# A change to a kernel

A Trainium2 kernel in Tile. Each change is traced through the code before it is run; then its result is given, and at the end why.

## The inputs

From the reference program:

~~~python
kernel_name = 'mk_adj_resnorm_d1_adj_256_054488'
def setup_inputs(seed: int = 0):
    np.random.seed(seed)
    _w = jnp.asarray
    def _rec_inputs():
        import jax
        import jax.numpy as jnp
        _gk = jax.random.key(seed)
        x = -7.109e-05 + 0.9999 * jax.random.normal(jax.random.fold_in(_gk, 1), (8, 2048, 256), jnp.float32)
        _a = jax.random.bernoulli(jax.random.fold_in(_gk, 2), 0.00390625, (2048, 2048))
        _a = jnp.logical_or(_a, jnp.swapaxes(_a, -1, -2))
        _a = jnp.logical_or(_a, jnp.eye(2048, dtype=bool))
        adj = _a.astype(jnp.int32)
        return x, adj
    x, adj = _rec_inputs()
    def _L0_gnn_setup():
        import jax, jax.numpy as jnp
        import numpy as np
        EPS = 1e-05
        def _layernorm(x, g, b):
            mu = jnp.mean(x, axis=-1, keepdims=True)
            var = jnp.mean(jnp.square(x - mu), axis=-1, keepdims=True)
            return (x - mu) * jax.lax.rsqrt(var + EPS) * g + b
        key = jax.random.key(seed)
        ks = jax.random.split(key, 8)
        F, N, C, H = (4096, 64, 256, 8)
        x = jax.random.normal(ks[0], (F, N, C), dtype=jnp.float32)
        adj = jax.random.randint(ks[1], (N, N), 0, 2, dtype=jnp.int32)
        adj = jnp.maximum(adj, jnp.eye(N, dtype=jnp.int32))
        s = 1.0 / np.sqrt(C)
        w_qkv = jax.random.normal(ks[2], (C, 3 * C), dtype=jnp.float32) * s
        w1 = jax.random.normal(ks[3], (C, C), dtype=jnp.float32) * s
        b1 = jnp.zeros((C,), dtype=jnp.float32)
        w2 = jax.random.normal(ks[4], (C, C), dtype=jnp.float32) * s
        b2 = jnp.zeros((C,), dtype=jnp.float32)
        ln1_g = jnp.ones((C,), jnp.float32)
        ln1_b = jnp.zeros((C,), jnp.float32)
        ln2_g = jnp.ones((C,), jnp.float32)
        ln2_b = jnp.zeros((C,), jnp.float32)
        return {'x': x, 'adj': adj, 'w_qkv': w_qkv, 'ln1_g': ln1_g, 'ln1_b': ln1_b, 'ln2_g': ln2_g, 'ln2_b': ln2_b, 'w1': w1, 'b1': b1, 'w2': w2, 'b2': b2}
    _L0_gnn_all = _L0_gnn_setup()
    _L0_gnn_in = {k: v for k, v in _L0_gnn_all.items() if k in ('w_qkv', 'ln1_g', 'ln1_b', 'ln2_g', 'ln2_b', 'w1', 'b1', 'w2', 'b2', )}
    del _L0_gnn_all
    return {
        "x": x,
        "adj": adj,
        "L0_gnn_w_qkv": _L0_gnn_in["w_qkv"],
        "L0_gnn_ln1_g": _L0_gnn_in["ln1_g"],
        "L0_gnn_ln1_b": _L0_gnn_in["ln1_b"],
        "L0_gnn_ln2_g": _L0_gnn_in["ln2_g"],
        "L0_gnn_ln2_b": _L0_gnn_in["ln2_b"],
        "L0_gnn_w1": _L0_gnn_in["w1"],
        "L0_gnn_b1": _L0_gnn_in["b1"],
        "L0_gnn_w2": _L0_gnn_in["w2"],
        "L0_gnn_b2": _L0_gnn_in["b2"],
    }
~~~

## The kernel

This version passes the check below. Parts that the changes do not touch are left out, as marked.

~~~python
import math
from collections import deque
from contextlib import ExitStack
import concourse.bass as bass
import concourse.tile as tile
from concourse import mybir
from concourse._compat import with_exitstack
from concourse.masks import make_identity
F32 = mybir.dt.float32
BF16 = mybir.dt.bfloat16
I32 = mybir.dt.int32
I8 = mybir.dt.int8
F8 = mybir.dt.float8e5
AF = mybir.ActivationFunctionType
ALU = mybir.AluOpType
AX = mybir.AxisListType
P = 128
H = 8
D = 32
CH = 512
EPS = 1e-5
SUM_MIN = 1e-25
SUM_MAX = 1e19
BANK, MORE, WAIT, TURNED, ROOM, INPUTS = -1, -2, -3, -4, -5, -10
STEP, UNIT, TURN, KEPT = 2200, 1024, 1400, 2200
MASKED = -57344.0
CODE = -5.0
BIG = 2.0 ** 64
LOWEST = -3.0e38
def stats(nc, small, t, mhalf):
    st = small.tile([P, nc.vector.BN_STATS_DIM], F32, name="st")
    nc.vector.bn_stats(st, t)
    mv = small.tile([P, nc.vector.BN_AGGR_DIM], F32, name="mv")
    nc.vector.bn_aggr(mv, st)
    rs = small.tile([P, 1], F32, name="rs")
    nc.gpsimd.tensor_scalar(rs, mv[:, 1:2], EPS, 1.0, op0=ALU.add, op1=ALU.mult)
    nc.gpsimd.tensor_tensor(rs, rs, mhalf, ALU.pow)
    return mv, rs
def in_columns(nc, out, lhsT, rhs, start, stop):
    for r in range(0, P, D):
        nc.tensor.matmul(out[r:r + D], lhsT[:, r:r + D], rhs, start=start, stop=stop)
def normalize(nc, dst, t, mv, rs):
    nc.vector.tensor_scalar(dst, t, mv[:, 0:1], rs, op0=ALU.subtract, op1=ALU.mult)
@with_exitstack
def fast_path(ctx, tc, cst, x, adj, out, RS):
    nc = tc.nc
    F, N, C = x.shape
    NCK, TPC, MB = N // CH, CH // P, N // P
    LD = 3
    dp = ctx.enter_context(tc.tile_pool(name="dp", bufs=1, space=bass.MemoryType.DRAM))
    mkp = ctx.enter_context(tc.tile_pool(name="mkp", bufs=MB // 2 + 1))
    ld = ctx.enter_context(tc.tile_pool(name="ld", bufs=LD))
    kp = ctx.enter_context(tc.tile_pool(name="kp", bufs=3 * NCK - 1))
    qp = ctx.enter_context(tc.tile_pool(name="qp", bufs=4))
    vp = ctx.enter_context(tc.tile_pool(name="vp", bufs=3 * NCK - 1))
    pp = ctx.enter_context(tc.tile_pool(name="pp", bufs=12))
    work = ctx.enter_context(tc.tile_pool(name="work", bufs=1))
    yp = ctx.enter_context(tc.tile_pool(name="yp", bufs=2))
    op = ctx.enter_context(tc.tile_pool(name="op", bufs=1))
    small = ctx.enter_context(tc.tile_pool(name="small", bufs=4))
    ps_s = [ctx.enter_context(tc.tile_pool(name=f"ps_s{i}", bufs=1, space=bass.MemoryType.PSUM)) for i in range(3)]
    ps_x = [ctx.enter_context(tc.tile_pool(name=f"ps_x{i}", bufs=1, space=bass.MemoryType.PSUM)) for i in range(2)]
    ctx.enter_context(tc.manual_schedule())
    ident, identb, wqkv, w1s, w2s = cst["ident"], cst["identb"], cst["wqkv"], cst["w1s"], cst["w2s"]
    state = {"pair": 0, "side": None, "turn": 0, "turned": False, "holder": None, "tails": 0, "credit": 0}
    def columns(out, lhsT, rhs, start, stop):
        state["credit"] -= 4 * out.shape[-1]
        in_columns(nc, out, lhsT, rhs, start, stop)
    def transposes(ps, src, ident=ident):
        state["credit"] -= TURN
        for j, s in enumerate(src):
            nc.tensor.transpose(ps[:, j * P:(j + 1) * P], s, ident)
    def score_pair():
        i = state["pair"]
        state["pair"] = (i + 1) % 3
        return ps_s[i].tile([P, 2, CH], F32, name=f"s{i}")
    def bank(dt=F32):
        shape = [P, CH] if dt == F32 else [P, 2, CH]
        if state["side"] is not None:
            i = 1 - state["side"]
            return ps_x[i].tile(shape, dt, name=f"x{i}")
        i = state["turn"]
        state["turn"] = (i + 1) % 5
        pool = ps_s[i] if i < 3 else ps_x[i - 3]
        return pool.tile(shape, dt, name=f"s{i}" if i < 3 else f"x{i - 3}")
    live = [None] * LD
    def take(shape, dt):
        live.pop(0)
        live.append(ld.tile(shape, dt, name="in"))
        return live[-1]
    def give(t):
        live[:] = [None if u is t else u for u in live]
    MD = dp.tile([NCK, MB // 2, P, 2 * CH // 4], I32, name="md")
    MK = {}
    def words(mask):
        return mask.rearrange("p b q -> p (b q)").bitcast(I32)
    def mask_piece(t, qc, k):
        MK[t, qc, k] = mkp.tile([P, 2, CH], F8, name="mask")
        return MK[t, qc, k]
    def mask_blocks(qc, mc, cv, to=None):
        for half in range(2):
            yield BANK
# ... lines 103 to 114 left out
    def load_mask(f, qc, k):
        nc.sync.dma_start(words(mask_piece(f, qc, k)), MD[qc, k])
    QT, KT, V, XT = {}, {}, {}, {}
    XD = [dp.tile([NCK, P, 2, CH], F32, name=f"xd{f}") for f in range(F)]
    def queries(f, c, xT):
        for g in range(2):
            yield from channels(QT, qp, "qT", (f, c, g), xT, g * P)
    def turn_rows(xc, xT):
        for a in range(2):
            yield BANK
            ps = bank()
            transposes(ps, [xc[:, j, a * P:(a + 1) * P] for j in range(TPC)])
            nc.scalar.copy(xT[:, a, :], ps)
    def turn(f, c):
        yield INPUTS - 2
        xc, xT = take([P, TPC, C], F32), take([P, 2, CH], F32)
        nc.sync.dma_start(xc, x[f, c * CH:(c + 1) * CH, :].rearrange("(j p) c -> p j c", p=P))
        yield 5
        yield from turn_rows(xc, xT)
        give(xc)
        yield 1
        nc.sync.dma_start(XD[f][c], xT)
        XT[f, c] = xT
        give(xT)
    def channels(store, pool, name, key, xT, k0):
        yield BANK
        ps = bank()
        for a in range(2):
            if a:
                yield MORE
            columns(ps, wqkv[:, a, k0:k0 + P], xT[:, a, :], start=(a == 0), stop=(a == 1))
        store[key] = pool.tile([P, CH], F32, name=name)
        nc.scalar.copy(store[key], ps)
    def reload(f, c):
        while (f, c) not in XT:
            yield 1
        yield INPUTS - 1
        xT = take([P, 2, CH], F32)
        nc.sync.dma_start(xT, XD[f][c])
        yield 5
        return xT
    def project(f, c, g, xT=None):
        if xT is None:
            xT = yield from reload(f, c)
            while len(KT) < (2 * f + g) * NCK + c:
                yield 1
        yield from channels(KT, kp, "kT", (f, c, g), xT, C + g * P)
        yield BANK
        ps = bank()
        for j in range(TPC):
            if j:
                yield MORE
            for a in range(2):
                columns(ps[:, j * P:(j + 1) * P], xT[:, a, j * P:(j + 1) * P],
                        wqkv[:, a, 2 * C + g * P:2 * C + (g + 1) * P], start=(a == 0), stop=(a == 1))
        v = vp.tile([P, TPC, P], F32, name="v")
        nc.scalar.copy(v, ps.rearrange("p (j c) -> p j c", c=P))
        V[f, c, g] = v
        give(xT)
    PT, O, OT, RC, DT = {}, {}, {}, {}, {}
    def scores(item):
        f, qc, g, mb = item
        pt = PT[item] = pp.tile([P, 4, CH], F32, name="p")
        ps2 = [score_pair() for _ in range(2)]
        for half in (1, 0):
            for j in range(2):
                r = D * (2 * half + j)
                nc.tensor.matmul(ps2[half][:, j, :], KT[f, mb // TPC, g][r:r + D, (mb % TPC) * P:(mb % TPC + 1) * P],
                                 QT[f, qc, g][r:r + D, :], start=True, stop=True)
        for half, ps in enumerate(ps2):
            nc.vector.tensor_tensor(pt[:, 2 * half:2 * half + 2, :], ps,
                                    MK[f, qc, mb // 2][:, mb % 2, None, :].to_broadcast([P, 2, CH]), ALU.add)
    def exponentials(item):
        nc.scalar.activation(PT[item], PT[item], AF.Exp, scale=1.0 / math.sqrt(D))
    LAST = MB - 1
    def values(item):
        f, qc, g, mb = item
        grp = (f, qc, g)
        if mb == 0:
            i = state["side"]
            O[grp] = ps_x[i].tile([P, CH], F32, name=f"x{i}")
        for h in range(4):
            r = D * h
            nc.tensor.matmul(O[grp][r:r + D, :], V[f, mb // TPC, g][:, mb % TPC, r:r + D], PT[item][:, h, :],
                             start=(mb == 0), stop=(mb == LAST))
        if mb == LAST:
            OT[grp] = op.tile([P, CH], F32, name=f"oT{g}")
            nc.scalar.copy(OT[grp], O.pop(grp))
    POOLED = (0, 3, 6, 8, 10, 12, 14)
    MOVED = ((1, 4, 7, 11), (2, 5, 9, 13))
    ALONE = 15
    ENDED = MB - 5
    SUM = 4
    def add_up(item):
        f, qc, g, mb = item
        for chain in MOVED:
            if mb in chain[1:] and not ((f, qc, g) == items[-1][:3] and mb >= ENDED):
                nc.gpsimd.dma_start(PT[f, qc, g, chain[0]], PT.pop(item), accum_op=ALU.add)
        if mb in POOLED[1:] and not ((f, qc, g) == items[-1][:3] and mb >= ENDED):
            first = PT[f, qc, g, POOLED[0]]
            nc.gpsimd.tensor_tensor(first, first, PT.pop(item), ALU.add)
    def norm(t, per=1):
        mv = small.tile([P, TPC, nc.vector.BN_AGGR_DIM], F32, name="mv")
        for j in range(TPC):
            st = small.tile([P, nc.vector.BN_STATS_DIM], F32, name="st")
            nc.vector.bn_stats(st, t[:, j, :])
            nc.vector.bn_aggr(mv[:, j, :], st)
            if j % per == per - 1:
                yield 1
        rs = small.tile([P, TPC], F32, name="rs")
        nc.gpsimd.tensor_scalar(rs, mv[:, :, 1], EPS, 1.0, op0=ALU.add, op1=ALU.mult)
        nc.gpsimd.tensor_tensor(rs, rs, cst["mhalf"], ALU.pow)
        nb = small.tile([P, TPC], F32, name="nb")
        nc.gpsimd.tensor_tensor(nb, mv[:, :, 0], rs, ALU.mult)
        nc.gpsimd.tensor_scalar(nb, nb, -1.0, 1.0, op0=ALU.mult, op1=ALU.mult)
        yield 2
        for j in range(TPC):
            nc.scalar.activation(t[:, j, :], t[:, j, :], AF.Identity, bias=nb[:, j:j + 1], scale=rs[:, j:j + 1])
            if j % per == per - 1:
                yield 1
    def rows(v):
        return v[:, None, :].to_broadcast([P, TPC, C])
    def denominator(f, qc, g, ready):
        grp = (f, qc, g)
        blocks = [ALONE, MOVED[0][0], POOLED[0], MOVED[1][0]]
        late = {2: ready - 1, 3: ready}
        if (f, qc, g) == items[-1][:3]:
            blocks = [POOLED[0], 11, 12, MOVED[0][0], 13, 14, MOVED[1][0], 15]
            late = {n: len(items) - k for n, k in ((2, 2), (3, 1), (4, 1), (5, 0), (6, 0), (7, 0))}
        yield BANK
        ps = bank()
        for n, block in enumerate(blocks):
            if n:
                yield MORE
            while state["now"] < late.get(n, 0):
                yield WAIT
            term = PT.pop((f, qc, g, block))
            state["credit"] -= 4 * CH
            for h in range(4):
                r = D * h
                nc.tensor.matmul(ps[r:r + D, :], cst["halves"][:, g, :], term[:, h, :], start=(n == 0), stop=(n == len(blocks) - 1))
        if g == 0:
            DT[f, qc] = op.tile([P, CH], F32, name="dT")
            nc.scalar.copy(DT[f, qc], ps)
            return
        dT = DT.pop((f, qc))
        nc.vector.tensor_tensor(dT, ps, dT, ALU.add)
        yield 1
        yield BANK
        ps = bank()
        transposes(ps, [dT[:, j::TPC] for j in range(TPC)])
        rc = RC[f, qc] = op.tile([P, TPC, H], F32, name="rc")
        den = ps.rearrange("p (j c) -> p j c", c=P)[:, :, ::D // 2]
        nc.vector.reciprocal(rc, den)
        nc.vector.tensor_tensor(RS[:, 0], RS[:, 0], den, ALU.add)
        nc.vector.tensor_tensor(RS[:, 1], RS[:, 1], den, ALU.min)
        begin = items.index((f, qc, g, LAST)) + SUM + 2
        start(begin, outcome(f, qc) if (f, qc) != (F - 1, NCK - 1) else finish(f, qc), begin)
    def outcome(f, qc):
        yield ROOM
        state["tails"] += 1
        xin = x[f, qc * CH:(qc + 1) * CH, :].rearrange("(p j) c -> p j c", p=P)
        y = yp.tile([P, TPC, C], F32, name="y")
        yield from divide(f, qc, y)
        nc.gpsimd.dma_start(y, xin, accum_op=ALU.add)
        begin = items.index((f, qc, 1, LAST)) + SUM + 2
        if (f, qc) == (F - 1, NCK - 2):
            xb = take([P, TPC, C], F32)
            nc.sync.dma_start(xb, xin)
            start(begin + 8, tail(f, qc, y, xin, 2, xb), begin + 11)
        else:
            start(begin + 10, tail(f, qc, y, xin), begin + 26)
    def divide(f, qc, y):
        rc = RC.pop((f, qc))
        for gg in range(2):
            oT = OT.pop((f, qc, gg))
            yield BANK
            ps = bank()
            transposes(ps, [oT[:, j::TPC] for j in range(TPC)])
            nc.vector.tensor_tensor(y[:, :, gg * P:(gg + 1) * P].rearrange("p j (h d) -> p j h d", d=D),
                                    ps.rearrange("p (j h d) -> p j h d", h=4, d=D),
                                    rc[:, :, gg::2, None].to_broadcast([P, TPC, 4, D]), ALU.mult)
    def tail(f, qc, y, xin, per=1, xb=None):
        yield from norm(y, per)
        yield from feed_forward(y)
        if xb is not None:
            nc.gpsimd.tensor_tensor(xb, xb, rows(cst["be2r"]), ALU.add)
        yield 1
        z = y
        yield from norm(z, per)
        nc.gpsimd.tensor_tensor(z, z, rows(cst["g2r"]), ALU.mult)
        yield 1
        nc.gpsimd.tensor_tensor(z, z, rows(cst["be2r"]) if xb is None else xb, ALU.add)
        yield 1
        if xb is None:
            nc.gpsimd.dma_start(z, xin, accum_op=ALU.add)
            yield 7
        yield from norm(z, per)
        nc.sync.dma_start(out[f, qc * CH:(qc + 1) * CH, :].rearrange("(p j) c -> p j c", p=P), z)
        state["tails"] -= 1
    def half_stats(t):
        mv = small.tile([P, 2, nc.vector.BN_AGGR_DIM], F32, name="mv")
        for j in range(2):
            st = small.tile([P, nc.vector.BN_STATS_DIM], F32, name="st")
            nc.vector.bn_stats(st, t[:, j, :])
            nc.vector.bn_aggr(mv[:, j, :], st)
        rs = small.tile([P, 2], F32, name="rs")
        nc.gpsimd.tensor_scalar(rs, mv[:, :, 1], EPS, 1.0, op0=ALU.add, op1=ALU.mult)
        nc.gpsimd.tensor_tensor(rs, rs, cst["mhalf"][:, 0:2], ALU.pow)
        return mv, rs
    def half_norm(t, mv, rs):
        nb = small.tile([P, 2], F32, name="nb")
        nc.vector.scalar_tensor_tensor(nb, mv[:, :, 0], -1.0, rs, op0=ALU.mult, op1=ALU.mult)
        for j in range(2):
            nc.scalar.activation(t[:, j, :], t[:, j, :], AF.Identity, bias=nb[:, j:j + 1], scale=rs[:, j:j + 1])
    def half_rows(h, y, xr, xb, yT, hT, dst):
        own = slice(2 * h, 2 * h + 2)
        q = slice(2 * h * P, 2 * (h + 1) * P)
        y, xr, xb = y[:, own], xr[:, own], xb[:, own]
        def row2(v):
            return v[:, None, :].to_broadcast([P, 2, C])
        nc.vector.tensor_tensor(y, y, xr, ALU.add)
        if h:
            yield
        found = half_stats(y)
        yield
        half_norm(y, *found)
        nc.gpsimd.tensor_tensor(xr, y, row2(cst["g1r"]), ALU.mult)
        nc.gpsimd.tensor_tensor(xr, xr, row2(cst["be1b2r"]), ALU.add)
        yield
        ps = bank()
        transposes(ps, [y[:, j, a * P:(a + 1) * P] for a in range(2) for j in range(2)])
        for a in range(2):
            nc.scalar.activation(yT[:, a, q], ps[:, a * 2 * P:(a + 1) * 2 * P], AF.Identity,
                                 bias=cst["be1c"][:, a:a + 1], scale=cst["g1c"][:, a:a + 1])
        yield
        ps = bank()
        for d in range(2):
            for a in range(2):
                columns(ps[:, d * 2 * P:(d + 1) * 2 * P], w1s[:, a, d * P:(d + 1) * P], yT[:, a, q], start=(a == 0), stop=(a == 1))
            nc.scalar.activation(hT[:, d, q], ps[:, d * 2 * P:(d + 1) * 2 * P], AF.Relu, bias=cst["b1s"][:, d:d + 1], scale=1.0)
        yield
        ps = bank()
        for j in range(2):
            for d in range(2):
                columns(ps[:, j * C:(j + 1) * C], hT[:, d, (2 * h + j) * P:(2 * h + j + 1) * P], w2s[:, d, :],
                        start=(d == 0), stop=(d == 1))
        z = y
        nc.vector.tensor_tensor(z, ps.rearrange("p (b c) -> p b c", c=C), xr, ALU.add)
        found = half_stats(z)
        yield
        half_norm(z, *found)
        yield
        nc.vector.tensor_tensor(z, z, row2(cst["g2r"]), ALU.mult)
        nc.vector.tensor_tensor(z, z, xb, ALU.add)
        found = half_stats(z)
        yield
        half_norm(z, *found)
        nc.sync.dma_start(dst[:, own], z)
    def finish(f, qc):
        y = yp.tile([P, TPC, C], F32, name="y")
        xr, xb = state["rows"]
        yield from divide(f, qc, y)
        yT, hT = (work.tile([P, 2, CH], F32, name=n) for n in ("turned", "hT"))
        dst = out[f, qc * CH:(qc + 1) * CH, :].rearrange("(p j) c -> p j c", p=P)
        both = [half_rows(h, y, xr, xb, yT, hT, dst) for h in range(2)]
        while both:
            for e in list(both):
                if next(e, both) is both:
                    both.remove(e)
            yield 1
    def feed_forward(y):
        yield TURNED
        state["turned"] = True
        yT = work.tile([P, 2, CH], F32, name="turned")
        for a in range(2):
            yield BANK
            ps = bank()
            transposes(ps, [y[:, j, a * P:(a + 1) * P] for j in range(TPC)])
            nc.scalar.activation(yT[:, a, :], ps, AF.Identity, bias=cst["be1c"][:, a:a + 1], scale=cst["g1c"][:, a:a + 1])
        yield 1
        nc.gpsimd.tensor_tensor(y, y, rows(cst["g1r"]), ALU.mult)
        yield 1
        nc.gpsimd.tensor_tensor(y, y, rows(cst["be1b2r"]), ALU.add)
        hT = work.tile([P, 2, CH], F32, name="hT")
        for d in range(2):
            yield BANK
            ps = bank()
            for a in range(2):
                if a:
                    yield MORE
                columns(ps, w1s[:, a, d * P:(d + 1) * P], yT[:, a, :], start=(a == 0), stop=(a == 1))
            nc.scalar.activation(hT[:, d, :], ps, AF.Relu, bias=cst["b1s"][:, d:d + 1], scale=1.0)
        state["turned"] = False
        yield 1
        z = y
        for jj in range(0, TPC, 2):
            yield BANK
            ps = bank()
            for j in range(jj, jj + 2):
                if j > jj:
                    yield MORE
                for d in range(2):
                    columns(ps[:, (j - jj) * C:(j - jj + 1) * C], hT[:, d, j * P:(j + 1) * P], w2s[:, d, :],
                            start=(d == 0), stop=(d == 1))
            nc.vector.tensor_tensor(z[:, jj:jj + 2, :], ps.rearrange("p (b c) -> p b c", c=C), z[:, jj:jj + 2, :], ALU.add)
    fill = []
    def start(t, gen, due):
        fill.append([t, gen, 1, due])
        fill.sort(key=lambda e: e[3])
    def resume(e, t):
        e[2] = next(e[1], None)
        state["holder"] = e if e[2] in (MORE, WAIT) else None if state["holder"] is e else state["holder"]
        if e[2] is None:
            fill.remove(e)
        elif e[2] > 0:
            e[0] = t + e[2]
    def advance(t, finish=False):
        state["credit"] = min(max(state["credit"], 0) + STEP, KEPT)
        state["now"] = t
        free = not state["holder"]
        def more():
            if state["holder"] and state["holder"][2] == WAIT:
                return False
            due = [e[3] for e in fill if e[2] == BANK and e[0] <= t or e is state["holder"]]
            return finish or state["credit"] >= UNIT or min(due) <= t
        if state["holder"]:
            resume(state["holder"], t)
            while state["holder"] and more():
                resume(state["holder"], t)
        inputs = True
        for e in list(fill):
            while e[2] is not None and e[0] <= t and e is not state["holder"]:
                if e[2] == BANK:
                    if not free or not more():
                        break
                    free = False
                elif e[2] < INPUTS:
                    inputs = inputs and not any(u is not None for u in live[:INPUTS - e[2]])
                    if not inputs:
                        break
                elif e[2] == TURNED and state["turned"] or e[2] == ROOM and state["tails"] == 2:
                    break
                resume(e, t)
            while e is state["holder"] and more():
                resume(e, t)
    items = [(f, qc, g, mb) for f in range(F) for qc in range(NCK) for g in range(2) for mb in range(MB)]
    LEAD = 2
    FRAME = 2 * NCK * MB
    def ask(f, c):
        xT = yield from reload(f, c)
        yield from queries(f, c, xT)
        give(xT)
    NEXT = {1: [(turn, 0)], 2: [(ask, 1)], 20: [(turn, 1)], 34: [(ask, 2)], 40: [(project, 0, 0)], 50: [(turn, 2)],
            60: [(project, 1, 0)], 66: [(ask, 3)], 72: [(turn, 3)], 80: [(project, 2, 0)], 98: [(ask, 0)], 100: [(project, 3, 0)],
            104: [(project, 0, 1)], 108: [(project, 1, 1)], 112: [(project, 2, 1)], 116: [(project, 3, 1)]}
    def begin():
        todo = deque((qc, c) for qc in range(NCK) for c in range(NCK))
        rows, cols = [], deque()
        def fetch():
            if todo:
                qc, c = todo.popleft()
                t = pp.tile([P, 4, CH], F32, name="p").bitcast(I32)
                nc.sync.dma_start(t, adj[qc * CH:(qc + 1) * CH, c * CH:(c + 1) * CH].rearrange("(j p) m -> p j m", p=P))
                cols.append((qc, c, t))
        for c in range(NCK):
            rows.append(pp.tile([P, 4, CH], F32, name="p"))
            xc = rows[c][:, 0:2, :].rearrange("p a (b c) -> p (a b) c", c=C)
            nc.sync.dma_start(xc, x[0, c * CH:(c + 1) * CH, :].rearrange("(j p) c -> p j c", p=P))
            fetch()
        fetch()
        while cols:
            qc, c, col = cols.popleft()
            if c % 2 == 0:
                two = pp.tile([P, 4, CH], F32, name="p").rearrange("p a q -> p (a q)").bitcast(BF16)
            cv = two[:, c % 2 * TPC * CH:(c % 2 + 1) * TPC * CH].rearrange("p (j m) -> p j m", m=CH)
            for half, what in enumerate((CODE, MASKED)):
                part = slice(half * 2 * P, (half + 1) * 2 * P)
                nc.vector.tensor_scalar(cv[:, :, part], col[:, :, part], 0.0, what, op0=ALU.is_le, op1=ALU.mult)
            fetch()
            xT = rows[c][:, 2:4, :]
            if qc == 0:
                yield from turn_rows(rows[c][:, 0:2, :].rearrange("p a (b c) -> p (a b) c", c=C), xT)
                nc.sync.dma_start(XD[0][c], xT)
                XT[0, c] = xT
                if c == 0:
                    yield from queries(0, 0, xT)
                yield from project(0, c, 0, xT)
            elif qc == 1:
                yield from project(0, c, 1, xT)
            if qc and c % 2 == 0:
                out4 = take([P, 4, 2, CH], F8)
                give(out4)
            yield from mask_blocks(qc, c, cv, [out4[:, c % 2 * 2 + i] for i in range(2)] if qc else None)
            if (qc, c) == (1, NCK - 1):
                for k in range(LEAD):
                    scores(items[k])
                exponentials(items[0])
    for _ in begin():
        pass
    state["side"] = 0
    for t, (f, qc, g, mb) in enumerate(items):
        if g == 1 and mb % 2 and (f + 1 < F or qc + 1 < NCK):
            load_mask(f + (qc + 1) // NCK, (qc + 1) % NCK, mb // 2)
        for what, *which in NEXT.get(t % FRAME, []):
            to = f if what is ask and which[0] else f + 1
            if to < F:
                at = (0, 0, 0) if what is turn else (which[0], 0, 0) if what is ask else (0, which[1], which[0] * TPC)
                start(t, what(to, *which), t + 3 * MB if what is turn else items.index((to, *at)) - LEAD - 1)
        if t == len(items) - MB // 2:
            xr, xb = state["rows"] = [take([P, TPC, C], F32) for _ in range(2)]
            nc.sync.dma_start(xr, x[f, qc * CH:(qc + 1) * CH, :].rearrange("(p j) c -> p j c", p=P))
        if t == len(items) - 2:
            nc.gpsimd.tensor_tensor(xb, xr, rows(cst["be2r"]), ALU.add)
        if t:
            advance(t)
        if t + 1 < len(items):
            exponentials(items[t + 1])
        if t + LEAD < len(items):
            nf, _, ng, nmb = items[t + LEAD]
            t0 = t
            while (nf, nmb // TPC, ng) not in V:
                advance(t0, finish=True)
                t0 += 1
            scores(items[t + LEAD])
        values(items[t])
        add_up(items[t])
        if mb == LAST and t + 1 < len(items):
            start(t + 2, denominator(f, qc, g, t + SUM), t + SUM + 4)
        if t == len(items) - 3:
            start(t, denominator(f, qc, g, t), t)
    t = len(items)
    state["side"] = None
    while fill:
        t += 1
        advance(t, finish=True)
@with_exitstack
def general_path(ctx, tc, cst, x, adj, out):
    nc = tc.nc
    F, N, C = x.shape
    NT, NCK, TPC = N // P, N // CH, CH // P
    keep = ctx.enter_context(tc.tile_pool(name="gkeep", bufs=1))
    wk = ctx.enter_context(tc.tile_pool(name="gwork", bufs=1))
    small = ctx.enter_context(tc.tile_pool(name="gsmall", bufs=2))
    psp = ctx.enter_context(tc.tile_pool(name="gps", bufs=2, space=bass.MemoryType.PSUM))
    ident = cst["ident"]
    wqkv, w1s, w2s = cst["wqkv"], cst["w1s"], cst["w2s"]
    qsel = keep.tile([P, 2], F32, name="qsel")
    for i in range(4):
        for par in range(2):
            nc.gpsimd.memset(qsel[i * D:(i + 1) * D, par:par + 1], 1.0 / math.sqrt(D) / BIG if i % 2 == par else 0.0)
    KT = keep.tile([P, 2, N], F32, name="gk")
    QT = keep.tile([P, 2, N], F32, name="gq")
    V = keep.tile([P, NT, C], F32, name="gv")
    with tc.For_i(0, F, 1) as f:
        for c in range(NCK):
            xc = wk.tile([P, TPC, C], F32, name="gx")
            nc.sync.dma_start(xc, x[bass.ds(f, 1), c * CH:(c + 1) * CH, :].rearrange("o (j p) c -> p (o j) c", p=P))
            xT = wk.tile([P, 2, CH], F32, name="gxT")
            ps = psp.tile([P, 2, CH], F32, name="g")
            for a in range(2):
                for j in range(TPC):
                    nc.tensor.transpose(ps[:, a, j * P:(j + 1) * P], xc[:, j, a * P:(a + 1) * P], ident)
            nc.scalar.copy(xT, ps)
            for dst, k0 in ((KT, C), (QT, 0)):
                ps = psp.tile([P, 2, CH], F32, name="g")
                for g in range(2):
                    for a in range(2):
                        nc.tensor.matmul(ps[:, g, :], wqkv[:, a, k0 + g * P:k0 + (g + 1) * P], xT[:, a, :],
                                         start=(a == 0), stop=(a == 1))
                nc.scalar.copy(dst[:, :, c * CH:(c + 1) * CH], ps)
            ps = psp.tile([P, 2, CH], F32, name="g")
            psv = ps.rearrange("p a (b c) -> p (a b) c", c=C)
            for j in range(TPC):
                for a in range(2):
                    nc.tensor.matmul(psv[:, j, :], xT[:, a, j * P:(j + 1) * P], wqkv[:, a, 2 * C:],
                                     start=(a == 0), stop=(a == 1))
            nc.scalar.copy(V[:, c * TPC:(c + 1) * TPC, :], psv)
        with tc.For_i(0, N, P) as n0:
            xs = wk.tile([P, C], F32, name="gxs")
            nc.sync.dma_start(xs, x[bass.ds(f, 1), bass.ds(n0, P), :].rearrange("o p c -> p (o c)"))
            ai = wk.tile([P, N], I32, name="gai")
            nc.sync.dma_start(ai, adj[bass.ds(n0, P), :])
            adjs = wk.tile([P, N], F32, name="gadj")
            nc.vector.tensor_scalar(adjs, ai, 0.0, -1.0, op0=ALU.is_le, op1=ALU.mult)
            q = wk.tile([P, 2, P], F32, name="gqn")
            nc.vector.tensor_copy(q, QT[:, :, bass.ds(n0, P)])
            qz = wk.tile([P, 2, 2, P], F32, name="gqz")
            for par in range(2):
                nc.vector.tensor_scalar(qz[:, :, par, :], q, qsel[:, par:par + 1], None, op0=ALU.mult)
            y = wk.tile([P, C], F32, name="gy")
            for h in range(H):
                g, i = divmod(h, 4)
                j, par = divmod(i, 2)
                sm = wk.tile([P, N], F32, name="gsm")
                mx = small.tile([P, NCK], F32, name="gmx")
                for mc in range(NCK):
                    ps = psp.tile([P, CH], F32, name="g")
# ... lines 613 to 617 left out
                nb = small.tile([P, 1], F32, name="gnb")
                nc.vector.tensor_reduce(nb, mx, AX.X, ALU.max, negate=True)
                sums = small.tile([P, 1], F32, name="gsum")
                nc.scalar.activation(sm, sm, AF.Exp, bias=nb, scale=1.0, accum_out=sums)
                rsum = small.tile([P, 1], F32, name="grs")
                nc.vector.reciprocal(rsum, sums)
                o = psp.tile([P, D], F32, name="go")
                for mc in range(NCK):
                    pt = psp.tile([P, TPC, P], F32, name="g")
                    for r in range(TPC):
                        nc.tensor.transpose(pt[:, r, :], sm[:, mc * CH + r * P:mc * CH + (r + 1) * P], ident)
                    pts = wk.tile([P, TPC, P], F32, name="gpt")
# ... lines 630 to 639 left out
            py = psp.tile([P, 2, P], F32, name="g")
            for a in range(2):
                nc.tensor.transpose(py[:, a, :], y[:, a * P:(a + 1) * P], ident)
            yT = wk.tile([P, 2, P], F32, name="gyT")
            nc.scalar.copy(yT, py)
            ph = psp.tile([P, 2, P], F32, name="g")
# ... lines 646 to 648 left out
            hT = wk.tile([P, 2, P], F32, name="ghT")
            for d in range(2):
                nc.scalar.activation(hT[:, d, :], ph[:, d, :], AF.Relu, bias=cst["b1s"][:, d:d + 1], scale=1.0)
            pf = psp.tile([P, C], F32, name="g")
            for d in range(2):
                nc.tensor.matmul(pf, hT[:, d, :], w2s[:, d, :], start=(d == 0), stop=(d == 1))
            z = wk.tile([P, C], F32, name="gz")
# ... lines 656 to 681 left out
):
    nc = tc.nc
    F, N, C = x.shape
    assert C == H * D == 2 * P and N % CH == 0
    NCK, TPC = N // CH, CH // P
    const = ctx.enter_context(tc.tile_pool(name="const", bufs=1))
    cst = {}
    def weight(name, src):
        t = cst[name] = const.tile([P, 2, src.shape[1]], F32, name=name)
        nc.scalar.dma_start(t, src.rearrange("(a p) k -> p a k", p=P))
    def row_of(pool, name, v):
        t = cst[name] = pool.tile([P, C], F32, name=name)
        nc.gpsimd.dma_start(t, bass.AP(tensor=v.tensor, offset=v.offset, ap=[[0, P], [1, C]]))
    def cols_of(name, v):
        t = cst[name] = const.tile([P, 2], F32, name=name)
        nc.gpsimd.dma_start(t, v.rearrange("(a p) -> p a", p=P))
# ... lines 698 to 705 left out
    with tc.tile_pool(name="tmp", bufs=1) as tmp:
        row_of(tmp, "b2r", b2)
        nc.gpsimd.tensor_tensor(cst["be1b2r"], cst["be1b2r"], cst.pop("b2r"), ALU.add)
    cst["ident"] = const.tile([P, P], F32, name="ident")
    make_identity(nc, cst["ident"])
    cst["identb"] = const.tile([P, P], BF16, name="identb")
    nc.vector.tensor_copy(cst["identb"], cst["ident"])
    cst["ones"] = const.tile([P, D], F32, name="ones")
    nc.gpsimd.memset(cst["ones"], 1.0)
    cst["mhalf"] = const.tile([P, TPC], F32, name="mhalf")
    nc.gpsimd.memset(cst["mhalf"], -0.5)
    cst["halves"] = const.tile([P, 2, D], F32, name="halves")
# ... lines 718 to 720 left out
    RS = const.tile([P, 2, TPC, H], F32, name="RS")
# ... lines 722 to 724 left out
    with tc.tile_pool(name="gd", bufs=1) as gd, \
            tc.tile_pool(name="gdp", bufs=1, space=bass.MemoryType.PSUM) as gdp:
        ok = gd.tile([P, 2], F32, name="ok")
# ... lines 728 to 731 left out
        ps = gdp.tile([2, 1], F32, name="okp")
        nc.tensor.matmul(ps, ok, cst["ones"][:, 0:1], start=True, stop=True)
        n_ok = gd.tile([2, 1], F32, name="nok")
        nc.vector.tensor_copy(n_ok, ps)
        ps1 = gdp.tile([1, 1], F32, name="okq")
        nc.tensor.matmul(ps1, n_ok, cst["ones"][0:2, 0:1], start=True, stop=True)
        bad = gd.tile([1, 1], I32, name="bad")
        nc.vector.tensor_scalar(bad, ps1, 2.0 * P, None, op0=ALU.is_lt)
        flag = nc.values_load(bad[0:1, 0:1], min_val=0, max_val=1)
    with tc.If(flag > 0):
        with tc.tile_pool(name="grow", bufs=1) as grow:
# ... lines 743 to 745 left out
_PRE = "L0_gnn_"
_INS = ["x", "adj"] + [_PRE + n for n in ("w_qkv", "ln1_g", "ln1_b", "ln2_g", "ln2_b", "w1", "b1", "w2", "b2")]
_OUTS = [((8, 2048, 256), "float32")]
def kernel(**inputs):
# ... lines 750 to 756 left out
    for name in _INS:
        a = _np.ascontiguousarray(inputs[name])
        arrays[f"in_{name}_dram"] = a
        args.append(nc.dram_tensor(f"in_{name}_dram", a.shape, _mybir.dt.from_np(a.dtype), kind="ExternalInput").ap())
    for i, (shape, dtype) in enumerate(_OUTS):
        dt = _mybir.dt.from_np(_np.dtype(dtype))
        args.append(nc.dram_tensor(f"out_{i}_dram", shape, dt, kind="ExternalOutput").ap())
# ... lines 764 to 768 left out
~~~

## The check

Each version is built for the chip and then run in the instruction-level simulator with its race detector on. The run must end, and the outputs must be finite and agree with the reference within bounds. A version can fail by a data race, a semaphore race, a deadlock, NaN or inf, wrong values, a read of memory that it has not written, or a refusal by the build. The simulator fills memory that was never written with NaN and refuses most reads of bytes that still belong to an earlier tile. Tile gives a tile its slot at its first write; tiles of one tag take their slots in the order in which the code first writes them, while other ready work may be reordered; a deadlock over slots is found when the kernel is built.

## Change 1, to the kernel above

~~~diff
--- before.py
+++ after.py
@@ -171,11 +171,28 @@
         nc.scalar.copy(v, ps.rearrange("p (j c) -> p j c", c=P))
         V[f, c, g] = v
         give(xT)
+    ENDING = (F - 1, NCK - 1, 1)
+    HQ = CH // 2
     PT, O, OT, RC, DT = {}, {}, {}, {}, {}
     def scores(item):
         f, qc, g, mb = item
         pt = PT[item] = pp.tile([P, 4, CH], F32, name="p")
         ps2 = [score_pair() for _ in range(2)]
+        if item[:3] == ENDING:
+            h, k = divmod(mb, MB // 2)
+            for b in range(2):
+                m = 2 * k + b
+                for half in (1, 0):
+                    for j in range(2):
+                        r = D * (2 * half + j)
+                        nc.tensor.matmul(ps2[half][:, j, b * HQ:(b + 1) * HQ],
+                                         KT[f, m // TPC, g][r:r + D, (m % TPC) * P:(m % TPC + 1) * P],
+                                         QT[f, qc, g][r:r + D, h * HQ:(h + 1) * HQ], start=True, stop=True)
+            for half, ps in enumerate(ps2):
+                nc.vector.tensor_tensor(pt[:, 2 * half:2 * half + 2, :].rearrange("p a (b q) -> p a b q", b=2),
+                                        ps.rearrange("p a (b q) -> p a b q", b=2),
+                                        MK[f, qc, k][:, None, :, h * HQ:(h + 1) * HQ].to_broadcast([P, 2, 2, HQ]), ALU.add)
+            return
         for half in (1, 0):
             for j in range(2):
                 r = D * (2 * half + j)
@@ -190,6 +207,21 @@
     def values(item):
         f, qc, g, mb = item
         grp = (f, qc, g)
+        if grp == ENDING:
+            h, k = divmod(mb, MB // 2)
+            if k == 0:
+                O[grp] = ps_x[state["side"]].tile([P, CH], F32, name=f"x{state['side']}")
+            for b in range(2):
+                m = 2 * k + b
+                for i in range(4):
+                    r = D * i
+                    nc.tensor.matmul(O[grp][r:r + D, 0:HQ], V[f, m // TPC, g][:, m % TPC, r:r + D], PT[item][:, i, b * HQ:(b + 1) * HQ],
+                                     start=(m == 0), stop=(m == LAST))
+            if k == MB // 2 - 1:
+                if h == 0:
+                    OT[grp] = op.tile([P, CH], F32, name=f"oT{g}")
+                nc.scalar.copy(OT[grp][:, h * HQ:(h + 1) * HQ], O.pop(grp)[:, 0:HQ])
+            return
         if mb == 0:
             i = state["side"]
             O[grp] = ps_x[i].tile([P, CH], F32, name=f"x{i}")
@@ -203,16 +235,24 @@
     POOLED = (0, 3, 6, 8, 10, 12, 14)
     MOVED = ((1, 4, 7, 11), (2, 5, 9, 13))
     ALONE = 15
-    ENDED = MB - 5
     SUM = 4
     def add_up(item):
         f, qc, g, mb = item
+        if item[:3] == ENDING:
+            h = mb // (MB // 2) * (MB // 2)
+            if mb - h in (2, 4):
+                first = PT[f, qc, g, h]
+                nc.gpsimd.tensor_tensor(first, first, PT.pop(item), ALU.add)
+            elif mb - h == 3:
+                nc.gpsimd.dma_start(PT[f, qc, g, h + 1], PT.pop(item), accum_op=ALU.add)
+            return
         for chain in MOVED:
-            if mb in chain[1:] and not ((f, qc, g) == items[-1][:3] and mb >= ENDED):
+            if mb in chain[1:]:
                 nc.gpsimd.dma_start(PT[f, qc, g, chain[0]], PT.pop(item), accum_op=ALU.add)
-        if mb in POOLED[1:] and not ((f, qc, g) == items[-1][:3] and mb >= ENDED):
+        if mb in POOLED[1:]:
             first = PT[f, qc, g, POOLED[0]]
             nc.gpsimd.tensor_tensor(first, first, PT.pop(item), ALU.add)
+    CALM = (15, 0, 1)
     def norm(t, per=1):
         mv = small.tile([P, TPC, nc.vector.BN_AGGR_DIM], F32, name="mv")
         for j in range(TPC):
@@ -238,9 +278,6 @@
         grp = (f, qc, g)
         blocks = [ALONE, MOVED[0][0], POOLED[0], MOVED[1][0]]
         late = {2: ready - 1, 3: ready}
-        if (f, qc, g) == items[-1][:3]:
-            blocks = [POOLED[0], 11, 12, MOVED[0][0], 13, 14, MOVED[1][0], 15]
-            late = {n: len(items) - k for n, k in ((2, 2), (3, 1), (4, 1), (5, 0), (6, 0), (7, 0))}
         yield BANK
         ps = bank()
         for n, block in enumerate(blocks):
@@ -269,19 +306,25 @@
         nc.vector.tensor_tensor(RS[:, 0], RS[:, 0], den, ALU.add)
         nc.vector.tensor_tensor(RS[:, 1], RS[:, 1], den, ALU.min)
         begin = items.index((f, qc, g, LAST)) + SUM + 2
-        start(begin, outcome(f, qc) if (f, qc) != (F - 1, NCK - 1) else finish(f, qc), begin)
+        start(begin, outcome(f, qc), begin)
     def outcome(f, qc):
         yield ROOM
         state["tails"] += 1
         xin = x[f, qc * CH:(qc + 1) * CH, :].rearrange("(p j) c -> p j c", p=P)
         y = yp.tile([P, TPC, C], F32, name="y")
-        yield from divide(f, qc, y)
-        nc.gpsimd.dma_start(y, xin, accum_op=ALU.add)
         begin = items.index((f, qc, 1, LAST)) + SUM + 2
         if (f, qc) == (F - 1, NCK - 2):
             xb = take([P, TPC, C], F32)
             nc.sync.dma_start(xb, xin)
-            start(begin + 8, tail(f, qc, y, xin, 2, xb), begin + 11)
+            yield from divide(f, qc, y)
+            yield 1
+            nc.vector.tensor_tensor(y, y, xb, ALU.add)
+            start(begin + 3, tail(f, qc, y, xin, 2, xb), begin + 18)
+            return
+        yield from divide(f, qc, y)
+        nc.gpsimd.dma_start(y, xin, accum_op=ALU.add)
+        if f == F - 1:
+            start(begin + 7, tail(f, qc, y, xin, 2), begin + 18)
         else:
             start(begin + 10, tail(f, qc, y, xin), begin + 26)
     def divide(f, qc, y):
@@ -301,7 +344,9 @@
             nc.gpsimd.tensor_tensor(xb, xb, rows(cst["be2r"]), ALU.add)
         yield 1
         z = y
-        yield from norm(z, per)
+        yield from norm(z, per if per == 1 else TPC)
+        while xb is None and f == F - 1 and state["now"] % MB not in CALM:
+            yield 1
         nc.gpsimd.tensor_tensor(z, z, rows(cst["g2r"]), ALU.mult)
         yield 1
         nc.gpsimd.tensor_tensor(z, z, rows(cst["be2r"]) if xb is None else xb, ALU.add)
@@ -327,62 +372,99 @@
         nc.vector.scalar_tensor_tensor(nb, mv[:, :, 0], -1.0, rs, op0=ALU.mult, op1=ALU.mult)
         for j in range(2):
             nc.scalar.activation(t[:, j, :], t[:, j, :], AF.Identity, bias=nb[:, j:j + 1], scale=rs[:, j:j + 1])
-    def half_rows(h, y, xr, xb, yT, hT, dst):
-        own = slice(2 * h, 2 * h + 2)
-        q = slice(2 * h * P, 2 * (h + 1) * P)
-        y, xr, xb = y[:, own], xr[:, own], xb[:, own]
+    def closing(h):
+        f, qc, g = ENDING
+        own, part, t0 = slice(2 * h, 2 * h + 2), slice(h * HQ, (h + 1) * HQ), len(items) - MB // 2 * (2 - h)
+        terms = [(5, 6), (1, 7), (0, 7), (6, 8), (7, 8)]
+        dst = out[f, qc * CH + h * HQ:qc * CH + (h + 1) * HQ, :].rearrange("(p j) c -> p j c", p=P)
         def row2(v):
             return v[:, None, :].to_broadcast([P, 2, C])
+        yield BANK
+        ps = bank()
+        for n, (block, when) in enumerate(terms):
+            if n:
+                yield MORE
+            while state["now"] < t0 + when:
+                yield WAIT
+            term = PT.pop((*ENDING, block + h * MB // 2))
+            state["credit"] -= 4 * CH
+            for b in range(2):
+                for i in range(4):
+                    r = D * i
+                    nc.tensor.matmul(ps[r:r + D, 0:HQ], cst["halves"][:, g, :], term[:, i, b * HQ:(b + 1) * HQ],
+                                     start=(n + b == 0), stop=(n + b == len(terms)))
+        dT = DT[f, qc]
+        nc.vector.tensor_tensor(dT[:, part], ps[:, 0:HQ], dT[:, part], ALU.add)
+        if h == 0:
+            state["y"] = yp.tile([P, TPC, C], F32, name="y")
+            state["ff"] = [work.tile([P, 2, CH], F32, name=n) for n in ("turned", "hT")]
+        y, (yT, hT) = state["y"][:, own], state["ff"]
+        xr, xb = (t[:, own] for t in state["rows"])
+        def turned_sums():
+            ps = bank()
+            transposes(ps, [dT[:, part][:, j::2] for j in range(2)])
+            den = ps[:, 0:HQ].rearrange("p (j c) -> p j c", c=P)[:, :, ::D // 2]
+            rc = op.tile([P, 2, H], F32, name="rc")
+            nc.vector.reciprocal(rc, den)
+            return rc, den
+        def count(den):
+            nc.vector.tensor_tensor(RS[:, 0, own], RS[:, 0, own], den, ALU.add)
+            nc.vector.tensor_tensor(RS[:, 1, own], RS[:, 1, own], den, ALU.min)
+        yield 1
+        if h == 0:
+            yield BANK
+            rc, den = turned_sums()
+            count(den)
+        yield BANK
+        po = bank()
+        transposes(po, [OT[f, qc, gg][:, part][:, j::2] for gg in range(2) for j in range(2)])
+        if h:
+            rc, den = turned_sums()
+        for gg in range(2):
+            nc.vector.tensor_tensor(y[:, :, gg * P:(gg + 1) * P].rearrange("p j (h d) -> p j h d", d=D),
+                                    po[:, gg * HQ:(gg + 1) * HQ].rearrange("p (j h d) -> p j h d", h=4, d=D),
+                                    rc[:, :, gg::2, None].to_broadcast([P, 2, 4, D]), ALU.mult)
         nc.vector.tensor_tensor(y, y, xr, ALU.add)
+        found = half_stats(y)
         if h:
-            yield
-        found = half_stats(y)
-        yield
+            count(den)
+        yield 1
         half_norm(y, *found)
         nc.gpsimd.tensor_tensor(xr, y, row2(cst["g1r"]), ALU.mult)
         nc.gpsimd.tensor_tensor(xr, xr, row2(cst["be1b2r"]), ALU.add)
-        yield
+        yield BANK
         ps = bank()
         transposes(ps, [y[:, j, a * P:(a + 1) * P] for a in range(2) for j in range(2)])
         for a in range(2):
-            nc.scalar.activation(yT[:, a, q], ps[:, a * 2 * P:(a + 1) * 2 * P], AF.Identity,
+            nc.scalar.activation(yT[:, a, part], ps[:, a * HQ:(a + 1) * HQ], AF.Identity,
                                  bias=cst["be1c"][:, a:a + 1], scale=cst["g1c"][:, a:a + 1])
-        yield
-        ps = bank()
+        yield 1
         for d in range(2):
+            yield BANK
+            ps = bank()
             for a in range(2):
-                columns(ps[:, d * 2 * P:(d + 1) * 2 * P], w1s[:, a, d * P:(d + 1) * P], yT[:, a, q], start=(a == 0), stop=(a == 1))
-            nc.scalar.activation(hT[:, d, q], ps[:, d * 2 * P:(d + 1) * 2 * P], AF.Relu, bias=cst["b1s"][:, d:d + 1], scale=1.0)
-        yield
+                columns(ps[:, 0:HQ], w1s[:, a, d * P:(d + 1) * P], yT[:, a, part], start=(a == 0), stop=(a == 1))
+            nc.scalar.activation(hT[:, d, part], ps[:, 0:HQ], AF.Relu, bias=cst["b1s"][:, d:d + 1], scale=1.0)
+        yield 1
+        yield BANK
         ps = bank()
         for j in range(2):
+            if j:
+                yield MORE
             for d in range(2):
-                columns(ps[:, j * C:(j + 1) * C], hT[:, d, (2 * h + j) * P:(2 * h + j + 1) * P], w2s[:, d, :],
-                        start=(d == 0), stop=(d == 1))
+                columns(ps[:, j * C:(j + 1) * C], hT[:, d, part][:, j * P:(j + 1) * P], w2s[:, d, :], start=(d == 0), stop=(d == 1))
         z = y
         nc.vector.tensor_tensor(z, ps.rearrange("p (b c) -> p b c", c=C), xr, ALU.add)
         found = half_stats(z)
-        yield
+        yield 1
         half_norm(z, *found)
-        yield
+        yield 1
         nc.vector.tensor_tensor(z, z, row2(cst["g2r"]), ALU.mult)
         nc.vector.tensor_tensor(z, z, xb, ALU.add)
         found = half_stats(z)
-        yield
+        yield 1
         half_norm(z, *found)
-        nc.sync.dma_start(dst[:, own], z)
-    def finish(f, qc):
-        y = yp.tile([P, TPC, C], F32, name="y")
-        xr, xb = state["rows"]
-        yield from divide(f, qc, y)
-        yT, hT = (work.tile([P, 2, CH], F32, name=n) for n in ("turned", "hT"))
-        dst = out[f, qc * CH:(qc + 1) * CH, :].rearrange("(p j) c -> p j c", p=P)
-        both = [half_rows(h, y, xr, xb, yT, hT, dst) for h in range(2)]
-        while both:
-            for e in list(both):
-                if next(e, both) is both:
-                    both.remove(e)
-            yield 1
+        nc.sync.dma_start(dst, z)
     def feed_forward(y):
         yield TURNED
         state["turned"] = True
@@ -521,10 +603,11 @@
             if to < F:
                 at = (0, 0, 0) if what is turn else (which[0], 0, 0) if what is ask else (0, which[1], which[0] * TPC)
                 start(t, what(to, *which), t + 3 * MB if what is turn else items.index((to, *at)) - LEAD - 1)
-        if t == len(items) - MB // 2:
+        if t == len(items) - MB:
             xr, xb = state["rows"] = [take([P, TPC, C], F32) for _ in range(2)]
-            nc.sync.dma_start(xr, x[f, qc * CH:(qc + 1) * CH, :].rearrange("(p j) c -> p j c", p=P))
-        if t == len(items) - 2:
+            nc.sync.dma_start(xr.rearrange("p (h j) c -> p h j c", h=2),
+                              x[f, qc * CH:(qc + 1) * CH, :].rearrange("(h p j) c -> p h j c", h=2, p=P))
+        if t == len(items) - MB + 6:
             nc.gpsimd.tensor_tensor(xb, xr, rows(cst["be2r"]), ALU.add)
         if t:
             advance(t)
@@ -541,8 +624,9 @@
         add_up(items[t])
         if mb == LAST and t + 1 < len(items):
             start(t + 2, denominator(f, qc, g, t + SUM), t + SUM + 4)
-        if t == len(items) - 3:
-            start(t, denominator(f, qc, g, t), t)
+        for h in range(2):
+            if t == len(items) - MB // 2 * (2 - h) + 4:
+                start(t + 1, closing(h), len(items) + h)
     t = len(items)
     state["side"] = None
     while fill:
~~~

### Trace

1. The hunks, in order. Constants: F=8, NCK=4, TPC=4, MB=16, `len(items)`=1024, `HQ`=256, `ENDING`=(7,3,1), items 1008 to 1023.
- `scores`: for `ENDING`, item mb covers query half h and key blocks 2k, 2k+1; `ps_s` pairs, mask `MK[f, qc, k]`.
- `values`: one `O` tile per half in `ps_x[0]` (tag `x0`), columns `0:HQ`; `OT` (tag `oT1`) is filled by halves.
- `add_up`: new folding for `ENDING`; `ENDED` removed; `CALM` added.
- `denominator`: last-group case removed; always starts `outcome`.
- `outcome`, `tail`: for (7,2), `xb` is loaded first and added on VectorE; new start times; a `CALM` delay.
- `closing` replaces `half_rows` and `finish`; tags `y`, `turned`, `hT`, `rc`, bank `x1`.
- Main loop: `xr`, `xb` taken at t=1008; `xb` added at 1014; `closing(h)` started at t=1012 and 1020.
The deciding lines of `mask_blocks`, `general_path` and the kernel body are left out.

2. `scores` and `values` by hand. mb=0: h=0, k=0, m=0,1. mb=7: m=14,15. mb=8: h=1, m=0,1. mb=15: m=14,15. `pt[:, head, b*HQ:]` holds block 2k+b, and the mask slice `[:, None, :, h*HQ:(h+1)*HQ]` is (b, q), matching. Two `start=True` matmuls share a bank in disjoint columns; nothing accumulates there, and the Trainium skill, "PSUM — Partial Sum Buffer", says the first flag clears bits, not data. The four row tiles still go to four banks, `ps2[half][:, j]`. In `values`, `start=(m == 0)` fires once per quadrant `r`, `stop=(m == LAST)` at k=7, b=1. The masks (7,3,0..7) were loaded during qc=2, g=1, and `load_mask` is off for (7,3), so no slot is retaken.

3. Terms. `add_up` folds offsets 2 and 4 into 0 and 3 into 1, leaving 0,1,5,6,7, exactly the blocks in `terms`. Flags: `start=(n + b == 0)` only at n=0, b=0; `stop=(n + b == len(terms))` is 5, only at n=4, b=1. Are terms ready? For h=0, t0=1008: block 5 (item 1013) is popped at now≥1014, after `values(1013)`; block 7 (1015) at now≥1016. Exponentials are issued earlier still. For h=1 the loop after the items starts at `advance(1025)`, above all thresholds up to 1024.

4. Layout. `dT[:, part][:, j::2]` transposed puts query h*256+2p+j on partition p. `xr` uses `(h p j)` with j=2 and `dst` uses `(p j)` on 256 rows: the same row. `den` is `[P,2,128][::16]`, 8 values, fitting `rc` `[P,2,H]`. `po` order is gg then j, 256 columns per gg. Shapes close.

5. Slots of `ld` (3 bufs, tag `in`). `outcome(7,2)` has begin = 991+6 = 997, and now holds `xb` from then. At 1008 two more are taken: three live tiles, three slots. `xb` of (7,2) is read last in its own tail, and none of the three waits on another's release.

6. Schedule of `tail(7,2)`. It starts at 1000, due 1015. `norm(y, 2)` yields 1,1,2,1,1, so `feed_forward` begins no earlier than about 1006. `ROOM` does not delay much: `tail(7,1)` starts at 972 and `tails` is at most 1. One `BANK` step is granted per `advance` (`free = False`). Credit resets each step: `min(max(credit,0)+STEP, KEPT)` = 2200. `transposes` costs 1400; `columns` on 512 columns costs 2048, leaving 152 < `UNIT`, so each w1 group takes two steps; `columns` on 256 costs 1024 each, two per j, so each w2 group takes two steps as well. Earliest run: transposes at 1006 and 1007; gpsimd at 1008; w1 d=0 at 1009 and 1010; d=1 bank at 1011 (`free` is false at 1010 since a holder existed), ending 1012; `yield 1`; w2 jj=0 at 1013 and 1014; jj=2 at 1015, where `min(due) <= t` holds and it finishes at once.

7. Does `closing(0)` take the single side bank earlier? It is ready at 1013 with due 1024, sorted behind the tail (due 1015), so the tail wins each `BANK` while it asks. At 1013 the tail resumes from `yield 1`, reaches `BANK` in the same loop and takes it. `closing(0)` therefore gets the bank at about 1016, after the last read of the tail's `hT`. If the tail ran later, `closing(0)` could seize the bank in a gap from 1013 and hold it to 1016; the tail's remaining steps would then still win by due. `denominator(7,3,0)`, ready 1009, due 1015, also competes: it is started at t=1007 after the tail with the same due, so it sorts behind it.

8. Correction for that competitor. At 1008 the tail uses no bank, but the denominator is not ready until 1009. At 1009 the tail takes the bank; 1010 holder; 1011 tail; 1012 holder; 1013 tail; 1014 holder; 1015 tail, which clears `free`. So the denominator gets its bank at 1016, all four blocks at once as due has passed, and sets `DT[7,3]`. `closing(0)` gets the bank at 1017; each term costs 2048, so one term a step, ending 1021. `DT[f, qc]` exists by then.

9. Pressure on `pp` (12 bufs) from that delay. At step 1015, `scores(1017)` takes a slot. Live before: denominator terms of (7,3,0), four tiles; `ENDING` items 0,1,5,6,7,8; new item 9: eleven. At 1016 the four are popped. At 1017: item 11 written, closing pops block 5. Live stays under twelve: at 1020, blocks left 1 or 2, plus 8,9,12,13,14. The bound holds if the estimate of step 6 is right; one more step of delay gives twelve, two give thirteen for twelve slots. At 1015, though, a later tail still outranks the denominator for only its remaining steps, so this is possible, not shown.

10. Tag `oT1` (1 buf) is written at 1015 after `divide(7,2)` read the old tile near 998. Tag `y` (2 bufs): (7,2) and `state["y"]`; (7,1) has finished. `rc` for h=1 follows all h=0 reads only if `closing(1)` trails: it is due 1025, and h=0 reads `rc` at its `po` step, about 1023, before `closing(1)` finishes five terms. `turned` and `hT` are shared by `part`, disjoint columns, first written after the tail's reads.

11. Side bank. While `side` is 0, each `bank()` renews `x1`. For h=0, `count(den)` comes before `yield BANK`. For h=1, `po` and `turned_sums` need two banks together; its terms cannot end before now≥1024, that is 1025, when `side` is None and banks rotate; `count(den)` precedes the next yield. `O` for h=1 reuses `x0` after the copy at 1015. New VectorE instructions take at most one PSUM input each, and both SBUF inputs start at partition 0. The `CALM` loop ends as `now` advances.

12. Forecast. No certain fault appears. The riskiest places are the `pp` count near step 1015, closed by the pops in `denominator`, and the double bank in `closing(1)`, closed by `state["side"] = None`. A slot deadlock remains the possible failure; a pass is expected.

Verdict before the run: it passes the check (chance of passing: 69 in 100).

### Result

The version passed the check. It also gave the right result on a Trainium2 chip.

## Why change 1 passed

A near version failed with a data race:

~~~text
PsumBankConflict: PSUM bank conflict (core 0): PE WRITE(s1_26707) and the earlier PE WRITE(s1_26707) both use PSUM bank 2, partitions 0-31, and nothing orders them: the earlier instruction is PE instruction #14941 and engine PE is only synchronized with PE instructions through #14936. PSUM collision: two Tensor Engine matmuls from different row tiles (stationary operands at SBUF partitions 32 and 0, tiling mode 32x128) write the same PSUM bank quadrant (partitions 0-127 and 0-127) without ordering. The PE array runs different row tiles of one tiling mode concurrently; on trn2 this is NRT error 1004 (PSUM_COLLISION) at 4 or more fp32 columns per matmul and silently wrong sums at 1-2 columns.
[cut]
~~~

From that version to this one (the hunks that bear on the fault; 3 others are left out):

~~~diff
--- before.py
+++ after.py
@@ -183,15 +181,16 @@
         if item[:3] == ENDING:
             h, k = divmod(mb, MB // 2)
-            views = [ps.rearrange("p a (b q) -> p (a b) q", b=2) for ps in ps2]
-            for first in (0, 1):
-                for b in (1, 0):
-                    for a in range(2):
-                        i = 2 * a + (first + b) % 2
-                        r, m = D * i, 2 * k + b
-                        nc.tensor.matmul(views[b][:, i, :], KT[f, m // TPC, g][r:r + D, (m % TPC) * P:(m % TPC + 1) * P],
+            for b in range(2):
+                m = 2 * k + b
+                for half in (1, 0):
+                    for j in range(2):
+                        r = D * (2 * half + j)
+                        nc.tensor.matmul(ps2[half][:, j, b * HQ:(b + 1) * HQ],
+                                         KT[f, m // TPC, g][r:r + D, (m % TPC) * P:(m % TPC + 1) * P],
                                          QT[f, qc, g][r:r + D, h * HQ:(h + 1) * HQ], start=True, stop=True)
-            for b in range(2):
-                nc.vector.tensor_tensor(parted(pt)[:, b], views[b],
-                                        MK[f, qc, k][:, b, None, h * HQ:(h + 1) * HQ].to_broadcast([P, 4, HQ]), ALU.add)
+            for half, ps in enumerate(ps2):
+                nc.vector.tensor_tensor(pt[:, 2 * half:2 * half + 2, :].rearrange("p a (b q) -> p a b q", b=2),
+                                        ps.rearrange("p a (b q) -> p a b q", b=2),
+                                        MK[f, qc, k][:, None, :, h * HQ:(h + 1) * HQ].to_broadcast([P, 2, 2, HQ]), ALU.add)
             return
         for half in (1, 0):
~~~

The most fragile place is the new `ENDING` branch of `scores`, which puts two matmuls into each score bank. Its output `ps2[half][:, j, b * HQ:(b + 1) * HQ]` keeps it right. The bank is chosen by `half` and `j`, and so is `r = D * (2 * half + j)`. Both writes to a bank, b=0 and b=1, therefore come from one row tile. The earlier kernel was protected the same way: `ps2[half][:, j, :]` gave each head a whole bank.

The rule comes from the Trainium skill, "PSUM — Partial Sum Buffer": matmuls of different row tiles must not write one bank at the same time, and software has to order them. The message states the same rule and agrees with the page.

The near version wrote `views[b][:, i, :]`, a view of four 256-column slots over two banks. Heads i=0 and i=1 (r=0 and r=32) fell into the first bank, four matmuls apart, with only queue order between them. The message names `s1_26707`, bank 2 and stationary operands at partitions 32 and 0, likely those two heads. Disjoint columns did not help. That version on a chip: not run.

The trace in hindsight. Step 2 decided it: "four row tiles still go to four banks". Step 12 did not rank that risk.

By hand count (not run), an entry started inside `advance` misses that pass's `list(fill)`, so `outcome(7,2)` first runs at 998, not 997 (step 5), and `tail(7,2)` at 1001, not 1000 (step 6).
- Step 6: "transposes at 1006 and 1007"; they fall at 1007 and 1008. The w1 groups then run from 1013 to 1015 and the w2 groups at 1016 and 1017, one step each once the due of 1015 is reached.
- Step 7: "At 1013 the tail resumes from `yield 1`"; it has waited at `BANK` since 1010, behind the denominator. "at about 1016"; `closing(0)` gets the bank at 1018.
- Step 8: "gets its bank at 1016"; the denominator holds it from 1009 to 1012. "1017 … ending 1021"; `closing(0)` runs its terms from 1018 to 1022.
- Step 9: "eleven"; seven tiles are live at 1015.
- Step 10: "about 1023"; the `po` step is at 1025.

The build settles the `pp` deadlock doubt. Step 2's claim on mask slots holds: in the printed code `mask_blocks` is called only in `begin`, before the loop over the items.

To carry over. When a change packs several 32-row matmuls into column ranges of a shared PSUM tile, map each output slice to its bank and check that all unordered writes to one bank come from the same row tile (the same start partition of the stationary operand).
